# A change to a kernel

A Trainium2 kernel in Tile. Each change is traced through the code before it is run; then its result is given, and at the end why.

## The inputs

The reference program's inputs, by name, type and shape:

~~~text
x: float32 [64, 32, 256]
ctx_1024: float32 [64, 257, 128]
mask_BxS2_bf1: bool [64, 257]
L0_xattn_Wq: float32 [256, 2048]
L0_xattn_Wk: float32 [128, 1024]
L0_xattn_Wv: float32 [128, 1024]
L0_xattn_Wo: float32 [2048, 256]
L0_attn_Wqkv_w: float32 [768, 256]
L0_attn_Wqkv_b: float32 [768]
L0_attn_out_w: float32 [256, 256]
L0_attn_out_b: float32 [256]
L0_ffn_router_w: float32 [64, 256]
L0_ffn_w_gate: float32 [64, 256, 96]
L0_ffn_w_up: float32 [64, 256, 96]
L0_ffn_w_down: float32 [64, 96, 256]
L1_xattn_Wq: float32 [256, 2048]
L1_xattn_Wk: float32 [128, 2048]
L1_xattn_Wv: float32 [128, 2048]
L1_xattn_Wo: float32 [2048, 256]
L1_xattn_gq: float32 [128]
L1_xattn_gk: float32 [128]
L1_attn_wq_codes: float32 [256, 2048]
L1_attn_wq_scales: float32 [8, 2048]
L1_attn_bq: float32 [2048]
L1_attn_wk_codes: float32 [256, 2048]
L1_attn_wk_scales: float32 [8, 2048]
L1_attn_bk: float32 [2048]
L1_attn_wv_codes: float32 [256, 2048]
L1_attn_wv_scales: float32 [8, 2048]
L1_attn_bv: float32 [2048]
L1_attn_wo_codes: float32 [2048, 256]
L1_attn_wo_scales: float32 [64, 256]
L1_attn_bo: float32 [256]
L1_ffn_gate_w: float32 [256, 8]
L1_ffn_fc1_w: float32 [8, 256, 256]
L1_ffn_fc1_b: float32 [8, 256]
L1_ffn_fc2_w: float32 [8, 256, 256]
L1_ffn_fc2_b: float32 [8, 256]
L1_ffn_alpha: float32 [8]
~~~

## The kernel

This version passes the check below. Parts that the changes do not touch are left out, as marked.

~~~python
from contextlib import ExitStack
import concourse.bass as bass
import concourse.tile as tile
from concourse import mybir
from concourse.masks import make_identity
from concourse._compat import with_exitstack
F32 = mybir.dt.float32
FR = mybir.dt.float32r
I32 = mybir.dt.int32
U8 = mybir.dt.uint8
AF = mybir.ActivationFunctionType
ALU = mybir.AluOpType
AX = mybir.AxisListType
PSUM = bass.MemoryType.PSUM
DRAM = bass.MemoryType.DRAM
T, D, B, S = 2048, 256, 64, 32
KV, KVP, CD = 257, 258, 128
H, HD = 16, 128
NT = T // 128
GT = 2
NG = NT // GT
# ... lines 22 to 32 left out
DQ = lambda nc, k: nc.gpsimd if k == "vo" else nc.sync
GB = 10
GS = 4
XTB = 4
LN1 = 1
QNB = 2
PIPE = 5
UXB = 3
EHE = "a"
# ... lines 42 to 49 stand in the diff
KNB = 2
QTAG = "q"
# ... lines 52 to 63 stand in the diff
GA = 6
C1 = (512, 256)
FILL0 = 5
FILLN = 12
RT = "f"
PFH = 2
PFT = 3
RTN = (1, 1, 1, 1)
E, F, CAP = 64, 96, 64
# ... lines 73 to 78 stand in the diff
        nc = self.nc
        self.const = self.pool(ctx, "const", 1)
        self.dram = ctx.enter_context(tc.tile_pool(name="dram", bufs=1, space=DRAM))
        self.ln = self.pool(ctx, "ln", 2)
        self.ident = self.const.tile([128, 128], F32, name="ident")
        make_identity(nc, self.ident)
        self.mhalf = self.const.tile([128, 32], F32, name="mhalf")
        nc.gpsimd.memset(self.mhalf, -0.5)
        self.ccd = None
        self.slots()
        self.over = self.const.tile([1, 1], I32, name="over")
        self.xs = [io["x"]]
        for i, st in enumerate(STAGES):
            if st == "L0_ffn":
                if i:
                    self.xs[i] = self.x3[0][:T, :]
            self.xs.append(out if i == len(STAGES) - 1 else self.dram.tile([T, D], F32, name=f"x{i}"))
    def slots(self):
# ... lines 97 to 100 left out
        self.ybuf1 = [self.dram.tile([n * GN * 2, D], F32, name=f"ybuf1{h}") for h, n in enumerate((GA, NG - GA))]
    def empty(self, pool):
        nc = self.nc
        z = pool.tile([128, 1 + XW], F32, name="empty", bufs=1)
        nc.gpsimd.memset(z, 0.0)
        nc.gpsimd.memset(z[:, 0:1], 16384.0)
        nc.sync.dma_start(z[:, D + 1 : D + 2], self.io["rdum"])
        todo = []
        if "L0_ffn" in STAGES:
            todo += [(self.xbuf[1 + i * 128 : 1 + (i + 1) * 128, :], 1) for i in range(E * CAP // 128)]
            for k in range(2):
                for j in range(2):
                    todo += [(self.x3[k][j * TP + i : j * TP + min(i + 128, TP), :], 1) for i in range(0 if k or j else T, TP, 128)]
        if "L1_ffn" in STAGES:
            for b, a in zip(self.xbuf1, self.ybuf1):
                todo += [(b[1 + i : 129 + i, :], 0) for i in range(0, b.shape[0] - 1, 128)] + [(a[i : i + 128, :], 1) for i in range(0, a.shape[0], 128)]
        def fill(n, after=None):
            if after is not None and todo:
                nc.gpsimd.tensor_scalar(z[:, 1:2], after.bitcast(I32), 0.0, 0.0, ALU.mult, ALU.add)
            for _ in range(min(n, len(todo))):
                d, c = todo.pop(0)
                r, w = d.shape
                nc.sync.dma_start(d, z[:r, c : c + w])
# ... lines 124 to 131 stand in the diff
    def load_x(self, g, nm):
        xt = self.ln.tile([128, GT, D], F32, name=f"xt_{nm}{g}", tag="xt", bufs=XTB)
        self.nc.sync.dma_start(xt, self.src[g * GN : (g + 1) * GN, :].rearrange("(t p) d -> p t d", p=128))
        return xt
# ... lines 136 to 142 stand in the diff
            self.nc.tensor.matmul(out, a, b, start=start and k == 0, stop=stop and k == len(ps) - 1)
    def mm3r(self, out, ks):
        n = len(ks)
        for k, (lh, ll, rh, rl) in enumerate(ks):
            self.nc.tensor.matmul(out, lh, rh, start=k == 0, stop=False)
            self.nc.tensor.matmul(out, ll, rh, start=False, stop=False)
        for k, (lh, ll, rh, rl) in enumerate(ks):
            self.nc.tensor.matmul(out, lh, rl, start=False, stop=k == n - 1)
    def gcopy(self, out, src):
# ... lines 152 to 182 left out
    def layernorm_T(self, xt, nm, pool, bufs=1):
        return self.split_T(self.layernorm_of(xt, nm, pool, bufs), nm, pool, bufs)
    def layernorm_of(self, xt, nm, pool, bufs=1):
        xn = pool.tile([128, GT, D], F32, name=f"xn_{nm}", tag="xn", bufs=bufs)
        self.layernorm(xt, nm, xn)
        return xn
    def split_T(self, xn, nm, pool, bufs=1):
        xh = pool.tile([128, 2, GN], FR, name=f"xh_{nm}", tag="xh", bufs=bufs)
        xl = pool.tile([128, 2, GN], FR, name=f"xl_{nm}", tag="xl", bufs=bufs)
        self.split(xh, xl, self.transposed(nm, xn))
        return xh, xl
    def fold0(self, wp, fp):
        nc, io = self.nc, self.io
        wqk_h = wp.tile([128, 2, H, CD], FR, name="wqk_h")
        wqk_l = wp.tile([128, 2, H, CD], FR, name="wqk_l")
        for h4 in range(4):
            wq = fp.tile([128, 4, D], F32, name=f"f0wq{h4}", tag="f0wq")
            wk = fp.tile([128, 2, CD], F32, name=f"f0wk{h4}", tag="f0wk")
            nc.sync.dma_start(wq, io["L0_WqT"][:, h4 * 4 : h4 * 4 + 4, :])
            nc.sync.dma_start(wk, io["L0_WkT"][:, h4 * 2 : h4 * 2 + 2, :])
            for c in range(2):
                pt = self.psum(f"f0q{h4}{c}", "c")
                for j in range(4):
                    nc.tensor.matmul(pt[:, j * 128 : (j + 1) * 128], wq[:, j, c * 128 : (c + 1) * 128], wk[:, j // 2, :], start=True, stop=True)
# ... lines 207 to 209 left out
    def fold_vo(self, nm, wp, fp, wv_of, wo, tag):
        nc, io = self.nc, self.io
        wvo = tuple(wp.tile([128, H, D], FR, name=f"wvo{nm}_{k}") for k in "hl")
        for h2 in range(8):
# ... lines 214 to 218 left out
            for j in range(2):
                nc.tensor.matmul(pt[:, j * 256 : (j + 1) * 256], v[:, j % v.shape[1], :], o[:, j, :], start=True, stop=True)
# ... lines 221 to 254 left out
    def q_tiles(self, nm, g, f):
        return [tuple(self.xqt.tile([128, 4, 8, 32], FR, name=f"q{k}{nm}{g}{i}{f}", tag="qt" + k, bufs=QTB) for k in "hl")
# ... lines 257 to 262 left out
    def xattn(self, nm, prep, wvo_h, wvo_l, vos, vol=iter(()), more=iter(())):
# ... lines 264 to 267 left out
        for g in range(NG):
            nxt = prep(g + 1) if g + 1 < NG else None
            for i in range(GT):
                self.xattn_tile(nm, g * GT + i, i, cur, nxt, wvo_h, wvo_l, vos, vol)
                for _ in range(MORE):
                    next(more, None)
            cur = nxt
        for _ in more:
            pass
    def xattn_tile(self, nm, t, i, cur, nxt, wvo_h, wvo_l, vos, vol):
        xt, step, softmax = cur
        x, qt = xt[:, i, :], step.qt
        nc, io, pool, late = self.nc, self.io, self.xp, self.xlate
# ... lines 281 to 289 left out
        for j in range(4):
            b = t * 4 + j
            cc = self.xcc.tile([128, 2 * KVP + 4 * CD], FR, name=f"cc{nm}{b}", tag="cc", bufs=CCB)
            cTh, cTl = (cc[:, k * KVP : (k + 1) * KVP] for k in range(2))
            cNh, cNl = (cc[:, 2 * KVP + k * 2 * CD : 2 * KVP + (k + 1) * 2 * CD].rearrange("p (k c) -> p k c", k=2) for k in range(2))
            if nm == "a" or not self.ccd:
# ... lines 296 to 301 left out
                if nm == "a":
                    nc.sync.dma_start(self.ccd[b], cc.bitcast(F32))
            else:
                DQ(nc, 'cc').dma_start(cc.bitcast(F32), self.ccd[b])
# ... lines 306 to 310 left out
            for ch in range(4):
                ps = self.psum(f"s{nm}{b}_{ch}", "a")
                lh, ll = (a[:, j, (ch % 2) * 4 : (ch % 2) * 4 + 4, :].rearrange("p h q -> p (h q)") for a in qt[ch // 2][i])
                self.mm3(ps[:, :KVP], lh, ll, cTh, cTl, True, True)
                f(ch, ps, P[:, ch, :KV], mx[:, ch : ch + 1], sm[:, ch : ch + 1])
# ... lines 316 to 326 left out
            for k in range(2):
                pth = late.tile([128, 512], FR, name=f"pth{nm}{b}{k}", tag="pth", bufs=2)
                ptl = late.tile([128, 512], FR, name=f"ptl{nm}{b}{k}", tag="ptl", bufs=2)
                pts.append((pth, ptl))
# ... lines 331 to 339 left out
            if nxt:
                nxt[1](i * 4 + j)
            for _ in range(VOL):
# ... lines 343 to 357 left out
        for h in range(H):
            self.mm3(y[:, :D], ath[h // 8][:, h % 8, :], atl[h // 8][:, h % 8, :], wvo_h[:, h, :], wvo_l[:, h, :], h == 0, False)
        for h in range(4):
            nc.tensor.matmul(y[:, :D], pm[:, h].rearrange("r b q -> r (b q)"), vo[:, h, :], start=False, stop=h == 3)
        nc.vector.tensor_tensor(x, x, y[:, :D], ALU.add)
        self.store_x(t, x)
    def L0_xattn(self):
        nc, tc = self.nc, self.tc
# ... lines 366 to 372 stand in the diff
                fp = self.pool(e2, "f0", 2, "right")
                wqk_h, wqk_l = self.fold0(wq, fp)
                def wv_of(h2):
                    v = fp.tile([128, 1, CD], F32, name=f"f0wv{h2}", tag="f0wv")
                    nc.sync.dma_start(v, self.io["L0_WvT"][:, h2 : h2 + 1, :])
# ... lines 378 to 385 stand in the diff
                nc.sync.dma_start(mb, self.mbias[b : b + 1, :].broadcast_to([128, KV]))
                def f(ch, ps, P, mx, sm):
                    nc.vector.tensor_tensor_reduce(P, ps[:, :KV], mb, -SCALE, BIG / 128, ALU.add, ALU.min, accum_out=mx)
                    nc.scalar.activation(P, P, AF.Exp, bias=mx, scale=-1.0, accum_out=sm)
                return f
            def prep(g):
                xt = self.load_x(g, "a")
                xh, xl = self.layernorm_T(xt, f"a{g}", self.xp, 2)
                def step(h2):
                    if h2 % 4 == 0:
                        step.qt.append(self.q_tiles("a", g, h2 // 4))
                    pt = self.psum(f"q0{g}{h2}", "c")
                    for i in range(2):
                        for c in range(2):
                            self.mm3(pt[:, i * GN : (i + 1) * GN], wqk_h[:, c, h2 * 2 + i, :], wqk_l[:, c, h2 * 2 + i, :],
                                     xh[:, c, :], xl[:, c, :], c == 0, c == 1)
                    self.q_store(step.qt, h2, pt)
# ... lines 403 to 409 stand in the diff
            self.xattn("a", prep, *self.wvo0, vos, vol, more)
    def load_split(self, pool, tmp, nm, src, shape, he="g", le="g", parts=1, bufs=None, tag="ld_raw"):
        hi = pool.tile(shape, FR, name=nm + "_hi", tag=nm + "_hi", bufs=bufs)
        lo = pool.tile(shape, FR, name=nm + "_lo", tag=nm + "_lo", bufs=bufs)
        step = shape[1] // parts
        for p in range(parts):
            raw = tmp.tile([shape[0], step] + shape[2:], F32, name=f"{nm}_raw{p}", tag=tag)
            sl = slice(p * step, (p + 1) * step)
            self.nc.sync.dma_start(raw, src[:, sl, :])
            self.split(hi[:, sl, :], lo[:, sl, :], raw, he=he, le=le)
        return hi, lo
    def L0_attn(self, es):
        nc, tc, io = self.nc, self.tc, self.io
        AD = 16
        asc = float(1.0 / AD ** 0.5)
        if True:
            wp = self.pool(es, "aw", 1, "right")
            with ExitStack() as e2:
# ... lines 428 to 434 stand in the diff
            mk = wp.tile([128, 8], F32, name="mk8")
            mv = wp.tile([128, 4], F32, name="mk4")
            nc.sync.dma_start(bqk, io["L0a_bqk"])
            nc.sync.dma_start(bv, io["L0a_bv"].broadcast_to([128, D]))
            nc.sync.dma_start(bo, io["L0a_bo"].broadcast_to([128, D]))
            nc.sync.dma_start(mk, io["m_8"])
            nc.sync.dma_start(mv, io["m_4"])
            def group(g):
# ... lines 443 to 454 left out
                for i in range(GT):
# ... lines 456 to 478 left out
                    ps = self.psum(f"as{t}", "a")
                    p3 = ps.rearrange("p (n k) -> p n k", k=32)
# ... lines 481 to 509 left out
                    nc.gpsimd.tensor_tensor(xt[:, i, :], xt[:, i, :], bo, ALU.add)
                    py = self.psum(f"ay{t}", "c")
                    for c in range(2):
                        self.mm3(py[:, :D], ah[:, c, :], al[:, c, :], oh[:, c, :], ol[:, c, :], c == 0, c == 1)
                    nc.vector.tensor_tensor(xt[:, i, :], xt[:, i, :], py[:, :D], ALU.add)
                    self.store_x(t, xt[:, i, :])
                return xt
            return group
    def L0_router(self, es, keep):
# ... lines 519 to 526 stand in the diff
            nc.sync.dma_start(self.off, io["off"])
            nc.sync.dma_start(rtok, io["rtok0"])
            rw = rp.tile([128, 2, E], F32, name="rw")
            nc.sync.dma_start(rw, io["router_T"])
            ecol = rp.tile([128, E], F32, name="ecol")
            nc.sync.dma_start(ecol, io["ecol"].broadcast_to([128, E]))
            ut32 = rp.tile([128, 128], F32, name="ut32")
            nc.sync.dma_start(ut32, io["ut"])
            ut = rp.tile([128, 128], BF, name="ut")
            on = rp.tile([128, 128], BF, name="on")
            nc.vector.tensor_copy(ut, ut32)
            nc.gpsimd.memset(on, 1.0)
            M = rp.tile([128, NT, E], BF, name="M")
            def group(g, xt):
                X = r2.tile([128, GT, XW], F32, name=f"xn_c{g}", tag="xnf")
# ... lines 542 to 544 left out
                xT = r2.tile([128, 2, GN], F32, name=f"xT_c{g}", tag="xTf")
                nc.scalar.copy(xT, self.transposed(f"c{g}", xn, "r"))
                for i in range(GT):
# ... lines 548 to 551 left out
                    l8 = r2.tile([128, 8], F32, name=f"l8{t}", tag="l8")
                    nb = r2.tile([128, 1], F32, name=f"nb{t}", tag="nbr")
                    sm = r2.tile([128, 1], F32, name=f"rs{t}", tag="rsm")
                    s = r2.tile([128, E], F32, name=f"sc{t}", tag="scr")
                    s2 = r2.tile([128, E], F32, name=f"s2{t}", tag="s2r")
                    m8 = r2.tile([128, 8], F32, name=f"m8{t}", tag="m8r")
# ... lines 558 to 569 left out
                    pp = self.psum(f"rp{t}", "r")
# ... lines 571 to 573 left out
                    V = r2.tile([128, E], F32, name=f"V{t}", tag="Vr")
                    pe = r2.tile([128, E], F32, name=f"pe{t}", tag="per")
                    d8 = r2.tile([128, 8], F32, name=f"d8{t}", tag="d8r")
                    si = r2.tile([128, 8], F32, name=f"si{t}", tag="sir")
                    sii = r2.tile([128, 8], I32, name=f"sii{t}", tag="siir")
# ... lines 579 to 583 left out
                    nc.vector.tensor_tensor(sii, si, d8, ALU.add)
                    for k in range(8):
                        d = nc.gpsimd.indirect_dma_start(
                            xbuf, bass.IndirectOffsetOnAxis(ap=sii[:, k : k + 1].bitcast(mybir.dt.uint32), axis=0), X[:, i, :], None,
                            bounds_check=E * CAP, oob_is_err=False)
                        tc.declare_no_dep(d.ins, group="scatter", reason="each row is one token's")
                        tc.add_to_no_dep_group("scatter", d.ins)
            return group
    def L0_experts(self, es):
# ... lines 593 to 599 stand in the diff
                nc.sync.dma_start(wgu, io["w_gu"][:, e4 * 4 : e4 * 4 + 4])
                nc.sync.dma_start(wd, io["w_down"][:, e4 * 4 : e4 * 4 + 4])
                xb = r2.tile([128, 2, XW], F32, name=f"xb{e4}", tag="xb")
                ri = r2.tile([128, 2], I32, name=f"ri{e4}", tag="ri")
                ws = r2.tile([128, 2], F32, name=f"ws{e4}", tag="ws")
                nc.sync.dma_start(xb, xbuf[1 + e4 * 256 : 1 + (e4 + 1) * 256, :].rearrange("(n p) d -> p n d", p=128))
                nc.gpsimd.tensor_scalar(ri, xb[:, :, D], self.off, 1.0, ALU.add, ALU.mult)
                for j in range(2):
                    js = slice(j * 64, j * 64 + 64)
                    e0 = D + 1 + e4 * 4 + j
                    self.gcopy(ws[js], xb[js].rearrange("p n w -> p (n w)")[:, e0 : e0 + XW + 3 : XW + 2])
                yb = r2.tile([128, 2, D], F32, name=f"yb{e4}", tag="yb")
                xbT = r2.tile([128, 2, 2, 128], F32, name=f"xbT{e4}", tag="xbT")
# ... lines 613 to 624 left out
                hm = r2.tile([128, 2, F], F32, name=f"hm{e4}", tag="hm")
# ... lines 626 to 630 left out
                hT = r2.tile([F, 2, 128], F32, name=f"hT{e4}", tag="hT")
                nc.vector.tensor_copy(hT.rearrange("p n s -> p (n s)"), ph[:F, :256])
                py = self.psum(f"py{e4}", "c")
                for n in range(2):
                    for j in range(2):
                        nc.tensor.matmul(py[j * 64 : j * 64 + 64, n * 256 : (n + 1) * 256], hT[:, n, j * 64 : j * 64 + 64],
                                         wd[:, n * 2 + j, :], start=True, stop=True)
# ... lines 638 to 642 left out
    def L0_sum(self, pool, g):
        nc = self.nc
        xt = self.load_x(g, "c2")
        rows = lambda x, r0: x[r0 + g * GN : r0 + (g + 1) * GN, :].rearrange("(t p) d -> p t d", p=128)
        for k, src in enumerate((rows(self.x3[0], TP), rows(self.x3[1], 0), rows(self.x3[1], TP))):
# ... lines 648 to 708 left out
    def fold1(self, wk, w1, fp):
        nc, io = self.nc, self.io
        self.wk1 = (wk.tile([128, H, CD], FR, name="wk1_h"), wk.tile([128, H, CD], FR, name="wk1_l"))
        self.wq1 = self.dram.tile([8, 128, 2, 2, 256], F32, name="wq1")
        gg = w1.tile([128, 2], F32, name="gg")
        nc.sync.dma_start(gg, io["L1_g"])
        nc.vector.tensor_tensor(gg[:, 0:1], gg[:, 0:1], gg[:, 1:2], ALU.mult)
        for h2 in range(8):
            sl = slice(h2 * 2, h2 * 2 + 2)
            qr = fp.tile([128, 2, 256], F32, name=f"qr1{h2}", tag="qr1")
            qs = fp.tile([128, 2, 2, 256], F32, name=f"qs1{h2}", tag="qs1")
            nc.sync.dma_start(qr, io["L1_Wq"][:, :, h2 * 256 : (h2 + 1) * 256])
            self.split(qs[:, 0].bitcast(FR), qs[:, 1], qr, he="g", le="g")
            nc.sync.dma_start(self.wq1[h2], qs)
            kr = fp.tile([128, 2, CD], F32, name=f"kr1{h2}", tag="kr1")
            nc.sync.dma_start(kr, io["L1_WkT"][:, sl, :])
            nc.gpsimd.tensor_scalar(kr, kr, gg[:, 0:1], 1.0, ALU.mult, ALU.mult)
            self.split(self.wk1[0][:, sl, :], self.wk1[1][:, sl, :], kr, he="g", le="g")
        def wv_of(h2):
            v = fp.tile([128, 2, CD], F32, name=f"f1wv{h2}", tag="f1wv")
            nc.sync.dma_start(v, io["L1_WvT"][:, h2 * 2 : h2 * 2 + 2, :])
            return v
        self.wvo1 = self.fold_vo("1", w1, fp, wv_of, "L1_Wo", "r")
        self.vos1 = self.dram.tile([B, 4, 3, 4 * D], F32, name="vosd")
        for _ in self.vo_last("d", self.vos1, fp, *self.wvo1, "r"):
            pass
    def L1_xattn(self, source):
# ... lines 736 to 747 stand in the diff
            wkh, wkl = self.wk1
            def softmax_of(qn):
                def softmax(b):
                    kn = self.xlate.tile([128, 4, KVP], F32, name=f"kn{b}", tag="kn", bufs=KNB)
                    k0 = b * KV
                    while k0 < (b + 1) * KV:
                        nb, o = k0 // 1024, k0 % 1024
                        n = min((b + 1) * KV - k0, 1024 - o)
                        for hh in range(4):
                            src = self.knd[nb].rearrange("(c hh) k -> hh c k", hh=4)[hh : hh + 1, :, o : o + n]
                            DQ(nc, "kn").dma_start(kn[hh * 32 : (hh + 1) * 32, :, k0 - b * KV : k0 - b * KV + n],
                                              src.broadcast_to([32, 4, n]))
                        k0 += n
                    def f(ch, ps, P, mx, sm):
                        nc.vector.tensor_tensor_reduce(P, ps[:, :KV], kn[:, ch, :KV], qn[:, ch, b % 8 : b % 8 + 1], -BIG, ALU.mult, ALU.max,
                                                       accum_out=mx)
                        nb = xp.tile([128, 1], F32, name=f"nb1{b}{ch}", tag="nb", bufs=4)
# ... lines 765 to 771 left out
            def prep(g):
                xt = xts.pop(g)
                xh, xl = self.layernorm_T(xt, f"d{g}", xe, LN1)
                qn = xp.tile([128, 4, 8], F32, name=f"qn{g}", tag="qn")
                def step(h2):
                    if h2 % 4 == 0:
                        step.qt.append(self.q_tiles("d", g, h2 // 4))
                    if g + 1 < NG and h2 == 0:
                        xts[g + 1] = source(g + 1)
                    wq = xe.tile([128, 2, 2, 256], FR, name=f"wq{g}{h2}", tag="wq")
                    DQ(nc, 'wq').dma_start(wq.bitcast(F32), self.wq1[h2])
                    pq = self.psum(f"q1{g}{h2}", QTAG)
                    for j in range(2):
                        hs = slice(j * HD, (j + 1) * HD)
                        for c in range(2):
                            self.mm3(pq[:, j * GN : (j + 1) * GN], wq[:, 0, c, hs], wq[:, 1, c, hs], xh[:, c, :], xl[:, c, :], c == 0, c == 1)
                    qh = xe.tile([128, 2, GN], FR, name=f"qnh{g}{h2}", tag="qnh", bufs=QNB)
                    ql = xe.tile([128, 2, GN], FR, name=f"qnl{g}{h2}", tag="qnl", bufs=QNB)
                    sq = xe.tile([128, 8, 2, 32], F32, name=f"sq1{g}{h2}", tag="sq1", bufs=QNB)
# ... lines 791 to 807 left out
    def L1_attn_weights(self, pool):
        nc, io = self.nc, self.io
        self.wd = {(nm, h4): self.dram.tile([128, 2, 512], F32, name=f"wd{nm}{h4}") for nm in "qkvo" for h4 in range(4)}
        bad = pool.tile([128, 32], F32, name="bad", bufs=1)
        n = 0
        for h4 in range(4):
            for nm in "qkvo":
                for c in range(2):
                    co = pool.tile([128, 512], F32, name=f"co{nm}{h4}{c}", tag="co")
                    sc = pool.tile([128, 512], F32, name=f"sc{nm}{h4}{c}", tag="sc")
                    hi = pool.tile([128, 512], FR, name=f"hi{nm}{h4}{c}", tag="hi")
                    src = [io[f"L1a_{nm}{k}"] for k in "cs"]
                    if nm == "o":
                        h = h4 * 4 + c * 2
                        src = [a[:, h : h + 2, :].rearrange("p h d -> p (h d)") for a in src]
                    else:
                        src = [a[:, c, h4 * 512 : (h4 + 1) * 512] for a in src]
                    nc.sync.dma_start(co, src[0])
                    for r in range(4):
                        nc.sync.dma_start(sc[r * 32 : (r + 1) * 32], src[1][r : r + 1].broadcast_to([32, 512]))
                    nc.gpsimd.tensor_tensor(co, co, sc, ALU.mult)
                    nc.sync.dma_start(self.wd[nm, h4][:, c, :], co)
                    self.gcopy(hi, co)
                    if BADE == "v":
                        nc.vector.scalar_tensor_tensor(sc, co, 1.0, hi.bitcast(F32), ALU.mult, ALU.not_equal, accum_out=bad[:, n : n + 1])
                    else:
                        nc.gpsimd.tensor_tensor(sc, co, hi.bitcast(F32), ALU.subtract)
                        nc.scalar.activation(sc, sc, AF.Abs, accum_out=bad[:, n : n + 1])
                    n += 1
                    yield
        b1 = pool.tile([128, 1], F32, name="bad1", bufs=1)
        on = pool.tile([128, 1], F32, name="bado", bufs=1)
        nc.vector.tensor_reduce(b1, bad, AX.X, ALU.add)
        nc.vector.tensor_scalar(b1, b1, 0.0, None, ALU.not_equal)
        nc.gpsimd.memset(on, 1.0)
        pt = self.psum("pbad", "c")
        nc.tensor.matmul(pt[0:1, 0:1], b1, on, start=True, stop=True)
        self.inexact = self.const.tile([1, 1], F32, name="inexact")
        nc.vector.tensor_copy(self.inexact, pt[0:1, 0:1])
    def L1_attn(self, exact, ffn=None, fill=iter(())):
# ... lines 848 to 861 stand in the diff
            nxt = xt, self.layernorm_T(xt, "e0", aq)
            W, bv = {}, []
            for h4 in range(4):
                for nm in "qkvo":
                    if nm == "o":
                        bv.append((wp if h4 else wq).tile([128, 512], F32, name=f"bv1{h4}"))
                        nc.sync.dma_start(bv[h4], io["L1a_bv"][:, h4 * 512 : (h4 + 1) * 512].broadcast_to([128, 512]))
                    src = self.wd[nm, h4]
                    hi = (wq if h4 == 0 and nm != "o" else wp).tile([128, 2, 512], FR, name=f"m{nm}h{h4}")
# ... lines 871 to 873 left out
                    else:
                        lo = wp.tile([128, 2, 512], FR, name=f"m{nm}l{h4}")
# ... lines 876 to 881 left out
            bo = a0.tile([128, D], F32, name="bo1", bufs=1)
            nc.sync.dma_start(bo, io["L1a_bo"].broadcast_to([128, D]))
            rg = self.L1_router(wp, rp) if ffn else None
            PTb = [wp.tile([128, GT, 4, 4, 32], F32, name=f"PTb{i}") for i in range(2)]
# ... lines 886 to 888 left out
            route = iter(())
            for g in range(NG):
                self.group = g
                xt, (xh, xl) = nxt
                py = [self.psum(f"my{g}{i}", "b") for i in range(GT)]
                for i in range(GT):
                    nc.gpsimd.tensor_tensor(xt[:, i, :], xt[:, i, :], bo, ALU.add)
                for h4 in range(4):
                    if h4 == PFH and g + 1 < NG:
                        x_ = self.load_x(g + 1, "e")
                        xn_ = self.layernorm_of(x_, f"e{g + 1}", aq)
                    if h4 == PFT and g + 1 < NG:
                        nxt = x_, self.split_T(xn_, f"e{g + 1}", aq)
                    for _ in range(RTN[h4]):
                        next(route, None)
                    qk = {}
                    for r, nm in enumerate("qk"):
                        wh, wl = W[nm, h4]
                        t = aq.tile([128, 4, GN], F32, name=f"m{nm}{g}{h4}", tag=f"m{nm}T")
                        qk[nm] = t
                        for j2 in range(2):
                            pt = self.psum(f"mq{nm}{g}{h4}{j2}", "c")
                            for j in range(2):
                                h = h4 * 4 + j2 * 2 + j
                                for c in range(2):
                                    hs = (j2 * 2 + j) * HD
                                    self.mm3(pt[:, j * GN : (j + 1) * GN], wh[:, c, hs : hs + HD], wl and wl[:, c, hs : hs + HD],
                                             xh[:, c, :], xl[:, c, :], c == 0, c == 1)
                                nc.scalar.activation(t[:, j2 * 2 + j, :], pt[:, j * GN : (j + 1) * GN], AF.Identity, bias=bb[:, r, h : h + 1])
                    v = ap.tile([128, GT, 512], F32, name=f"mv{g}{h4}", tag="mvv")
                    wh, wl = W["v", h4]
                    for i in range(GT):
                        ts = slice(i * 128, (i + 1) * 128)
                        pv = self.psum(f"mv{g}{h4}{i}", "c")
                        for c in range(2):
                            self.mm3(pv, xh[:, c, ts], xl[:, c, ts], wh[:, c, :], wl and wl[:, c, :], c == 0, c == 1)
                        nc.vector.tensor_tensor(v[:, i, :], pv, bv[h4], ALU.add)
                    ps = self.psum(f"ms{g}{h4}", "a")
                    p4 = ps[:, :256].rearrange("p (i h k) -> p i h k", i=GT, h=4)
                    for i in range(GT):
                        for b in range(4):
                            for j in range(4):
                                ts = slice(i * 128 + b * 32, i * 128 + b * 32 + 32)
                                nc.tensor.matmul(p4[b * 32 : (b + 1) * 32, i, j, :], qk["q"][:, j, ts], qk["k"][:, j, ts], start=True, stop=True,
                                                 tile_position=(0, b * 32))
                    p3 = ps[:, :256].rearrange("p (n k) -> p n k", k=32)
                    mx = ap.tile([128, 8], F32, name=f"mmx{g}{h4}", tag="mmx")
                    sm = ap.tile([128, 8], F32, name=f"msm{g}{h4}", tag="msm")
                    P = a0.tile([128, 8, 32], F32, name=f"mP{g}{h4}", tag="mP")
                    PT = a0.tile([128, GT, 4, 32], F32, name=f"mPT{g}{h4}", tag="mPT")
# ... lines 939 to 962 left out
                    for _ in range(FPS):
# ... lines 964 to 968 left out
                for _ in route:
# ... lines 970 to 972 left out
            for _ in route:
                pass
    def L1_router(self, wp, ap):
# ... lines 976 to 978 left out
        gw = wp.tile([128, 2, NE], F32, name="gw")
        al = wp.tile([128, NE], F32, name="al8")
        ecol = wp.tile([128, 2, NE], F32, name="ecol1")
        rtok = wp.tile([128, NT, 2], F32, name="rtok")
        ut32 = wp.tile([128, 128], F32, name="ut132")
        ut = wp.tile([128, 128], BF, name="ut1")
        on = wp.tile([128, 128], BF, name="on1")
        M = wp.tile([128, NT, NE], BF, name="M1")
        ov = wp.tile([1, 2, NE], F32, name="ov")
# ... lines 988 to 994 left out
        def group(g, xt):
# ... lines 996 to 1002 left out
            for i in range(GT):
# ... lines 1004 to 1051 left out
                if t == u1 - 1:
# ... lines 1053 to 1056 left out
                    if hf:
                        os_ = wp.tile([1, 1], F32, name="os")
# ... lines 1059 to 1061 left out
    def expert_weights(self, e, pool, tmp, tag, bufs, he="g", le="g"):
        nc, io = self.nc, self.io
        raw = tmp.tile([128, 4, D], F32, name=f"er{tag}{e}", tag="eraw")
# ... lines 1065 to 1074 left out
    def expert(self, hf, e, W, up, tags, uxb=None):
# ... lines 1076 to 1080 left out
        xb = up.tile([128, NM, D + 1], F32, name=f"ux{nm}", tag="ux", bufs=uxb)[:, :N]
        nc.sync.dma_start(xb, self.xbuf1[hf][1 + e * C : 1 + (e + 1) * C, :].rearrange("(n p) d -> p n d", p=128))
        ri = up.tile([128, NM], I32, name=f"ui{nm}", tag="ui")[:, :N]
        nc.vector.tensor_copy(ri, xb[:, :, 0])
        xh = up.tile([128, 2, NM * 128], FR, name=f"uh{nm}", tag="uh")[:, :, :C]
        xl = up.tile([128, 2, NM * 128], FR, name=f"ul{nm}", tag="ul")[:, :, :C]
# ... lines 1087 to 1093 left out
        hf_ = up.tile([128, 2, NM * 128], F32, name=f"uf{nm}", tag="uf")[:, :, :C]
        hh = up.tile([128, 2, NM * 128], FR, name=f"uhh{nm}", tag="uhh")[:, :, :C]
        hl = up.tile([128, 2, NM * 128], FR, name=f"uhl{nm}", tag="uhl")[:, :, :C]
# ... lines 1097 to 1105 left out
        y = up.tile([128, NM, D], F32, name=f"uy{nm}", tag="uy")[:, :N]
        for n0 in range(0, N, 2):
            py = self.psum(f"uy{nm}{n0}", tags[2])
            m = min(2, N - n0)
            for n in range(n0, n0 + m):
                ns = slice(n * 128, (n + 1) * 128)
                ps = [(h[:, k, ns], w[:, 2 + k, :]) for h, w in ((hh, wh), (hh, wl), (hl, wh)) for k in range(2)]
                for k, (a, b) in enumerate(ps):
# ... lines 1114 to 1116 left out
            for n in range(n0, n0 + m):
                d = nc.gpsimd.indirect_dma_start(
                    self.ybuf1[hf], bass.IndirectOffsetOnAxis(ap=ri[:, n : n + 1].bitcast(mybir.dt.uint32), axis=0), y[:, n, :], None,
                    bounds_check=self.ybuf1[hf].shape[0] - 1, oob_is_err=False)
# ... lines 1121 to 1123 left out
    def L1_combine(self, up, g):
        nc = self.nc
        hf, r0 = g // GA, g % GA * GN * 2
        xt = self.load_x(g, "g")
        Y = up.tile([128, GT, 2, D], F32, name=f"Y{g}", tag="Y")
# ... lines 1129 to 1135 left out
    def L1_attn_ffn(self):
        nc, io = self.nc, self.io
        NE = 8
        with ExitStack() as es:
            kp = self.pool(es, "fk", 1, "right")
# ... lines 1141 to 1145 left out
            fp = self.pool(es, "fu", 1, "right")
            def fill():
                for e in range(nr):
                    W[e] = self.expert_weights(e, kp, fp, "r", nr)
                    yield
                while self.group <= GA:
                    yield
                for e in range(NE - nf, NE):
                    yield from self.expert(0, e, lambda e=e: self.expert_weights(e, fp, fp, "s", 1), fp, "fff")
            f = fill()
# ... lines 1156 to 1168 stand in the diff
                    return W[e]
                last = iter(())
                for hf, e in order + [(2, 0)]:
                    if hf < 2:
                        cur = self.expert(hf, e, lambda e=e: weights(e), up, "fgy", UXB)
                        for _ in range(PIPE):
                            next(cur)
                    for _ in last:
                        pass
                    last = cur
                    if hf == 1 and e >= 2 and e - 2 < GA:
                        self.L1_combine(up, e - 2)
                for g in range(GA, NG):
                    self.L1_combine(up, g)
    def L1_ffn(self):
        nc, tc, io = self.nc, self.tc, self.io
# ... lines 1185 to 1191 stand in the diff
            W2 = [self.load_split(wp, ap, f"fc2_{e}", io["fc2"][:, e], [128, 2, D], he="g", le="g") for e in range(NE)]
            gw = wp.tile([128, 2, NE], F32, name="gw")
            b1 = wp.tile([128, NE, 2], F32, name="b1")
            b2 = wp.tile([NE, D], F32, name="b2")
            al = wp.tile([128, NE], F32, name="al8")
            nc.sync.dma_start(gw, io["gate"])
            nc.sync.dma_start(b1, io["fc1_b"])
            nc.sync.dma_start(b2, io["fc2_b"])
            nc.sync.dma_start(al, io["alpha"].broadcast_to([128, NE]))
            for g in range(NG):
# ... lines 1202 to 1259 left out
                        t = g * GT + i
                        nc.vector.scalar_tensor_tensor(xt[:, i, :], py[:, i * D : (i + 1) * D], cb[:, i, e : e + 1], xt[:, i, :],
                                                       ALU.mult, ALU.add)
                for i in range(GT):
                    self.store_x(g * GT + i, xt[:, i, :])
    def run(self):
        self.xattn_setup()
        if "L0_xattn" in STAGES:
# ... lines 1268 to 1274 stand in the diff
                self.L1_xattn(source)
            elif "L0_ffn" in STAGES:
                self.stage("L0_ffn")
                for g in range(NG):
                    xt = source(g)
                    for i in range(GT):
                        self.store_x(g * GT + i, xt[:, i, :])
# ... lines 1282 to 1289 stand in the diff
            else:
                self.L1_attn(True)
                self.nc.vector.tensor_copy(self.over, self.inexact)
            rv = self.nc.values_load(self.over, min_val=0, max_val=1 << 20)
            with self.tc.If(rv > 0):
                self.L1_attn(False)
                if "L1_ffn" in STAGES:
                    self.L1_ffn()
        elif "L1_ffn" in STAGES:
            self.L1_ffn()
    def middle(self, es):
        attn, ffn, xattn = (n in STAGES for n in ("L0_attn", "L0_ffn", "L1_xattn"))
        wk = self.pool(es, "wk", 1)
        w1 = self.pool(es, "w1", 1)
# ... lines 1304 to 1312 stand in the diff
                if ffn:
                    rg = self.L0_router(e3, w1)
                for g in range(NG):
                    if attn:
                        xt = ag(g)
                    elif ffn:
                        self.stage("L0_ffn")
                        xt = self.load_x(g, "c")
                        self.nc.sync.dma_start(self.x3[0][g * GN : (g + 1) * GN, :].rearrange("(t p) d -> p t d", p=128), xt)
                    if ffn:
                        rg(g, xt)
            with ExitStack() as e3:
# ... lines 1325 to 1331 stand in the diff
            self.stage("L1_xattn")
            if ffn:
                self.src = self.x3[0][:T, :]
            r = self.L0_sum(gp, g) if ffn else self.load_x(g, "d")
            if xattn:
                self.stage("L1_xattn")
            return r
        return source
# ... lines 1340 to 1396 left out
def build(arrays):
    import concourse.bacc as bacc
    nc = bacc.Bacc("TRN2", target_bir_lowering=False, num_devices=1)
    io = {k: nc.dram_tensor(f"in_{k}_dram", a.shape, mybir.dt.from_np(a.dtype), kind="ExternalInput").ap()
          for k, a in arrays.items()}
# ... lines 1402 to 1405 left out
def kernel(**inputs):
    import numpy as np
    from concourse.bass_utils import run_bass_kernel_spmd
    arrays = layout({k: np.asarray(v) for k, v in inputs.items()})
    nc = build(arrays)
    r = run_bass_kernel_spmd(nc, [{f"in_{k}_dram": a for k, a in arrays.items()}], core_ids=[0])
    return r.results[0]["out_0_dram"]
~~~

## The check

Each version is built for the chip and then run in the instruction-level simulator with its race detector on. The run must end, and the outputs must be finite and agree with the reference within bounds. A version can fail by a data race, a semaphore race, a deadlock, NaN or inf, wrong values, a read of memory that it has not written, or a refusal by the build. The simulator fills memory that was never written with NaN and refuses most reads of bytes that still belong to an earlier tile. Tile gives a tile its slot at its first write; tiles of one tag take their slots in the order in which the code first writes them, while other ready work may be reordered; a deadlock over slots is found when the kernel is built. The race detector takes semaphore waits and drains, with what follows from them, as order. Queue order serves between TensorE's matmuls and transposes, except in the row-tile case below; on another engine it does not order a compute instruction's write after an earlier compute instruction's read, whatever the distance. It also counts as data races, when nothing orders them, two engines on one PSUM bank and 32-partition quadrant, reads included; two matmuls from different row tiles of one tiling mode into one bank and quadrant; and two Pool instructions in which different Q7 cores both read or both write the same 16 partitions, the cores being counted from each operand's start partition. A wait on an engine's compute instruction covers its earlier compute instructions. Most reads of SBUF or PSUM bytes last written under another tensor's name are refused, padding included.

## Change 1, to the kernel above

~~~diff
--- before.py
+++ after.py
@@ -42,8 +42,8 @@
 ELE = "v"
 CCB = 4
 NBE = lambda nc: nc.vector
-BANKS0 = {"a": 3, "b": 2, "c": 3}
-BANKS1 = {"c": 2, "q": 2, "a": 2, "b": 2}
+BANKS0 = "aaabbccc"
+BANKS1 = "ccqqaabb"
 PN = "c"
 ATB = 2
 VOL = 2
@@ -52,12 +52,12 @@
 PTAG = "q"
 YTAG = "c"
 XTAG = "c"
-BANKSB = {"c": 2, "a": 1, "b": 1, "r": 1, "k": 3}
+BANKSB = "ccabrkkk"
 NORM = {"a": "avav", "d": "avav"}
 KN_MODE = lambda n, q: "AAAAB"[(n * 4 + q) % 5]
 REB = 3
-BANKSE = {"a": 2, "c": 2, "f": 2, "b": 2}
-BANKSF = {"f": 2, "g": 2, "y": 4}
+BANKSE = "aacccfbb"
+BANKSF = "ffggyyyy"
 NF = 3
 NR = 2
 FPS = 2
@@ -73,6 +73,14 @@
 XW = D + 1 + E
 TP = T + CAP
 STAGES = ("L0_xattn", "L0_attn", "L0_ffn", "L1_xattn", "L1_attn", "L1_ffn")
+class Tags:
+    def __init__(self, k, es, name, bufs, side):
+        self.k, self.es, self.name, self.bufs, self.side, self.pools = k, es, name, bufs, side, {}
+    def tile(self, shape, dtype, name, tag=None, bufs=None):
+        t = tag or name
+        if t not in self.pools:
+            self.pools[t] = self.k.pool(self.es, f"{self.name}_{t}", bufs or self.bufs, self.side)
+        return self.pools[t].tile(shape, dtype, name=name, tag=t)
 class K:
     def __init__(self, ctx, tc, io, out):
         self.ctx, self.tc, self.nc, self.io = ctx, tc, tc.nc, io
@@ -124,8 +132,12 @@
         return fill
     def pool(self, es, name, bufs, side="left"):
         return es.enter_context(self.tc.tile_pool(name=name, bufs=bufs, side=side, reuse_waits="tile"))
-    def banks(self, es, name, **tags):
-        self.ps = {t: es.enter_context(self.tc.tile_pool(name=f"ps{name}{t}", bufs=n, space=PSUM, reuse_waits="tile")) for t, n in tags.items()}
+    def tags(self, es, name, bufs, side="left"):
+        return Tags(self, es, name, bufs, side)
+    def banks(self, es, name, tags):
+        self.ps = {t: [0] for t in tags}
+        for i, t in enumerate(tags):
+            self.ps[t].append(es.enter_context(self.tc.tile_pool(name=f"ps{name}{i}", bufs=1, space=PSUM, reuse_waits="tile")))
     def stage(self, nm):
         i = STAGES.index(nm)
         self.src, self.dst = self.xs[i], self.xs[i + 1]
@@ -136,7 +148,9 @@
     def store_x(self, t, x):
         self.nc.sync.dma_start(self.dst[t * 128 : (t + 1) * 128, :], x)
     def psum(self, name, tag):
-        return self.ps[tag].tile([128, 512], F32, name=name, tag=tag)
+        r = self.ps[tag]
+        r[0] = r[0] % (len(r) - 1) + 1
+        return r[r[0]].tile([128, 512], F32, name=name, tag=tag)
     def mm3(self, out, lh, ll, rh, rl, start, stop):
         ps = [(lh, rh)] + ([(lh, rl)] if rl is not None else []) + ([(ll, rh)] if ll is not None else [])
         for k, (a, b) in enumerate(ps):
@@ -366,7 +380,7 @@
         self.stage("L0_xattn")
         self.ccd = [self.dram.tile([128, 2 * KVP + 4 * CD], F32, name=f"ccd{b}") for b in range(B)]
         with ExitStack() as es:
-            self.banks(es, "a", **BANKS0)
+            self.banks(es, "a", BANKS0)
             self.w0 = self.pool(es, "w0", 1)
             wq = self.pool(es, "wqk", 1, "right")
             with ExitStack() as e2:
@@ -378,8 +392,8 @@
                     return v
                 self.mask_bias(fp)
                 self.wvo0 = self.fold_vo("0", self.w0, fp, wv_of, "L0_Wo", "b")
-            self.xp = self.pool(es, "xp", 2)
-            self.xlate = self.pool(es, "xq", 2)
+            self.xp = self.tags(es, "xp", 2)
+            self.xlate = self.tags(es, "xq", 2)
             self.xqt = self.xcc = self.xp
             def softmax(b):
                 mb = self.xp.tile([128, KV], F32, name=f"mb0{b}", tag="mb", bufs=2)
@@ -403,7 +417,7 @@
                 step.qt = []
                 return xt, step, softmax
             self.fill = self.empty(self.xlate)
-            wd = self.pool(es, "wd", 2, "right")
+            wd = self.tags(es, "wd", 2, "right")
             vos = self.dram.tile([B, 4, 3, 4 * D], F32, name="vosa")
             vol = self.vo_last("a", vos, wd, *self.wvo0, "c")
             more = self.L1_attn_weights(wd) if "L1_attn" in STAGES else iter(())
@@ -428,7 +442,7 @@
                 tmp = self.pool(e2, "awt", 2, "right")
                 wh, wl = self.load_split(wp, tmp, "L0a_W", io["L0a_W"], [128, 2, 3 * D], parts=2)
                 oh, ol = self.load_split(wp, tmp, "L0a_O", io["L0a_O"], [128, 2, D])
-            ap = self.pool(es, "ap", 2, "right")
+            ap = self.tags(es, "ap", 2, "right")
             bqk = wp.tile([128, 4], F32, name="bqk")
             bv = wp.tile([128, D], F32, name="bv0")
             bo = wp.tile([128, D], F32, name="bo0")
@@ -519,8 +533,8 @@
         nc, tc, io = self.nc, self.tc, self.io
         BF = mybir.dt.bfloat16
         if True:
-            rp = self.pool(es, "rp", 1, "right")
-            r2 = self.pool(es, "r2", 2, "right")
+            rp = self.tags(es, "rp", 1, "right")
+            r2 = self.tags(es, "r2", 2, "right")
             xbuf = self.xbuf
             self.off = keep.tile([128, 1], F32, name="off")
             rtok = rp.tile([128, NT], F32, name="rtok0")
@@ -593,7 +607,7 @@
         nc, tc, io = self.nc, self.tc, self.io
         xbuf = self.xbuf
         if True:
-            r2 = self.pool(es, "re", REB, "right")
+            r2 = self.tags(es, "re", REB, "right")
             for e4 in range(E // 4):
                 wgu = r2.tile([128, 4, 2, 2 * F], F32, name=f"wgu{e4}", tag="wgu")
                 wd = r2.tile([F, 4, D], F32, name=f"wd{e4}", tag="wd")
@@ -736,12 +750,12 @@
         nc, tc, io = self.nc, self.tc, self.io
         self.stage("L1_xattn")
         with ExitStack() as es:
-            self.banks(es, "d", **BANKS1)
-            self.xlate = self.pool(es, "xq1", 2)
-            self.xp = self.pool(es, "xp1", 2)
-            self.xqt = self.pool(es, "xt1", 2, "right")
-            self.xcc = self.pool(es, "xc1", 2, "right")
-            xe = self.pool(es, "xe1", 2, "right")
+            self.banks(es, "d", BANKS1)
+            self.xlate = self.tags(es, "xq1", 2)
+            self.xp = self.tags(es, "xp1", 2)
+            self.xqt = self.tags(es, "xt1", 2, "right")
+            self.xcc = self.tags(es, "xc1", 2, "right")
+            xe = self.tags(es, "xe1", 2, "right")
             xp = self.xp
             ones = xp.tile([128, 2], F32, name="ones", bufs=1)
             nc.gpsimd.memset(ones, 1.0)
@@ -848,14 +862,14 @@
         nc, tc, io = self.nc, self.tc, self.io
         self.stage("L1_attn")
         with ExitStack() as es:
-            self.banks(es, "e", **BANKSE)
-            wq = self.pool(es, "mw0", 1)
-            wp = self.pool(es, "mw", 1)
-            rp = self.pool(es, "mr", 2)
+            self.banks(es, "e", BANKSE)
+            wq = self.tags(es, "mw0", 1)
+            wp = self.tags(es, "mw", 1)
+            rp = self.tags(es, "mr", 2)
             bufs = 2 if exact else 1
-            a0 = self.pool(es, "mp0", bufs, "right")
-            aq = self.pool(es, "mpq", bufs, "right")
-            ap = self.pool(es, "mp", bufs, "right")
+            a0 = self.tags(es, "mp0", bufs, "right")
+            aq = self.tags(es, "mpq", bufs, "right")
+            ap = self.tags(es, "mp", bufs, "right")
             bb = wq.tile([128, 2, H], F32, name="bb")
             nc.sync.dma_start(bb, io["L1a_b"])
             xt = self.load_x(0, "e")
@@ -1156,13 +1170,13 @@
             self.L1_attn(True, True, f)
             self.stage("L1_ffn")
             with ExitStack() as e2:
-                self.banks(e2, "f", **BANKSF)
-                tmp = self.pool(e2, "ft", 2)
-                up = self.pool(e2, "up", 2)
+                self.banks(e2, "f", BANKSF)
+                tmp = self.tags(e2, "ft", 2)
+                up = self.tags(e2, "up", 2)
                 for _ in f:
                     pass
                 order = [(0, e) for e in range(NE - nf)] + [(1, e) for e in range(NE)]
-                wp = self.pool(e2, "fw", 1)
+                wp = self.tags(e2, "fw", 1)
                 def weights(e):
                     if e not in W:
                         W[e] = self.expert_weights(e, wp, tmp, f"p{e}", 1, he=EHE, le=ELE)
@@ -1185,7 +1199,7 @@
         NE = 8
         self.stage("L1_ffn")
         with ExitStack() as es:
-            self.banks(es, "f", a=3, b=2, c=3)
+            self.banks(es, "f", "aaabbccc")
             wp = self.pool(es, "gw", 1)
             ap = self.pool(es, "gp", 2)
             W1 = [self.load_split(wp, ap, f"fc1_{e}", io["fc1"][:, e], [128, 2, D], he="g", le="g") for e in range(NE)]
@@ -1268,7 +1282,7 @@
             self.L0_xattn()
         else:
             with ExitStack() as es:
-                self.empty(self.pool(es, "rp", 1, "right"))(1000)
+                self.empty(self.tags(es, "rp", 1, "right"))(1000)
         with ExitStack() as es:
             source = self.middle(es)
             if "L1_xattn" in STAGES:
@@ -1282,8 +1296,8 @@
         if "L1_attn" in STAGES:
             if "L0_xattn" not in STAGES:
                 with ExitStack() as es:
-                    self.banks(es, "w", c=2)
-                    for _ in self.L1_attn_weights(self.pool(es, "wd", 2, "right")):
+                    self.banks(es, "w", "cc")
+                    for _ in self.L1_attn_weights(self.tags(es, "wd", 2, "right")):
                         pass
             if "L1_ffn" in STAGES:
                 self.L1_attn_ffn()
@@ -1304,9 +1318,9 @@
         if ffn:
             gp = self.pool(es, "G", 2)
         with ExitStack() as e2:
-            self.banks(e2, "b", **BANKSB)
+            self.banks(e2, "b", BANKSB)
             if xattn:
-                kn = self.pool(e2, "kn", 2)
+                kn = self.tags(e2, "kn", 2)
             with ExitStack() as e3:
                 if attn:
                     ag = self.L0_attn(e3)
@@ -1325,7 +1339,7 @@
                 if ffn:
                     self.L0_experts(e3)
                 if xattn:
-                    self.fold1(wk, w1, self.pool(e3, "f1", 2, "right"))
+                    self.fold1(wk, w1, self.tags(e3, "f1", 2, "right"))
             if xattn:
                 self.knorm(kn)
         def source(g):
~~~

### Trace

1. Hunks, in order.
- `BANKS0`, `BANKS1`, `BANKSB`, `BANKSE`, `BANKSF` become strings. Counts are unchanged except `BANKSE`: c goes 2 to 3, f goes 2 to 1.
- New class `Tags`: one pool per tag, created at the first `tile()` call of that tag and entered on the ExitStack `es` at that moment.
- `banks`: one PSUM pool of `bufs=1` per letter. `psum`: round-robin in Python over the pools of the tag.
- `L0_xattn`: `xp`, `xlate` (left) and `wd` (right) become `Tags`.
- `L0_attn`: `ap`. `L0_router`: `rp`, `r2`. `L0_experts`: `r2`. All right side.
- `L1_xattn`: five pools. `L1_attn`: six pools. `L1_attn_ffn`: `tmp`, `up`, `wp` on `e2`; `kp` and `fp` stay plain pools.
- `L1_ffn` and `run`: string arguments; in `run` the `rp` and `wd` pools also become `Tags`.
- `middle`: `kn` on `e2` (left) and `f1` on `e3` (right) become `Tags`.
No compute instruction, DMA or index is added or removed.

2. The round-robin. For "aaabbccc", `self.ps["a"] = [0, p0, p1, p2]`. First call: `0 % 3 + 1 = 1`, then 2, then 3, then `3 % 3 + 1 = 1`. For a single bank, `r[0] % 1 + 1 = 1` every time. The index never reaches 0 or passes the end. Each of the five strings and "aaabbccc" has 8 letters, and a `[128, 512]` F32 tile is 2 KiB per partition, so each set fills exactly the 8 banks that the Trainium skill, "PSUM — Partial Sum Buffer", gives per partition.

3. Does a fixed bank create a slot cycle? A tile now waits for the release of the tile n calls earlier in its tag, where before it took any free slot. In `L1_attn`, `py = [self.psum(f"my{g}{i}", "b") for i in range(GT)]` takes pools 6 and 7 for g=0, again for g=1 and for g=7. Each waits on the previous group's tile in that pool, which two slots forced before as well. Tag c in one h4 trip: four `mq` tiles and two `mv` tiles are printed, each evacuated directly by `nc.scalar.activation` or `nc.vector.tensor_tensor`. Over three banks they run 1,2,3,1,2,3, and every reader precedes the tile three calls later. In `xattn_tile`, tag a takes `s{b}_{ch}` for ch 0..3, each read by `f(ch, ps, ...)` inside the same trip. A long-lived tile such as `y` could block a later tile bound to its bank, but the `y` allocation (lines 343 to 357) is left out. Its printed writes, the `mm3` over h and the matmuls of `pm` with `vo`, and its reader, the add into `x`, have no `psum` call between them.

4. Tag f with one bank. Users: `self.expert(0, e, ..., fp, "fff")` and probably the router through `RT = "f"`. Both are generators interleaved in program order. A deadlock could come from one f tile that stays live across a `yield` while the other generator writes a second f tile, or from two f tiles live together in `expert`. The printed part, `py = self.psum(f"uy{nm}{n0}", tags[2])`, is one tile per n0 trip, written, evacuated, then scattered from `y`. With C1 = (512, 256), N is 4 for hf=0, so n0 is 0 and 2, sequential. The earlier matmuls of `expert` (among lines 1087 to 1105) and the router body (1004 to 1051) are left out, so the yield positions are not visible. The printed lines show no overlap; the question stays open as a possible deadlock.

5. Row tiles. The Trainium skill, "PSUM — Partial Sum Buffer", forbids different row tiles in one bank at once. The printed matmuls with `tile_position=(0, b * 32)` are column tiles in row 0, and the operands of the other printed matmuls start in row 0 too. Two live tiles still never share a pool slot, so successive tiles in one bank remain ordered by release.

6. The `Tags.tile` signature is `(shape, dtype, name, tag=None, bufs=None)`. Every printed call on a converted pool passes `name=`, with at most `tag` and `bufs`. `z = pool.tile(..., name="empty", bufs=1)` gets a pool of 1. `xb = up.tile(..., tag="ux", bufs=uxb)` gets `UXB = 3` on the `Tags` object `up`, and the plain `fp` for the fill experts. `load_split` is called in print only with plain pools. `bufs` is fixed at the first call of a tag; `kn` (KNB), `qt` (QTB), `cc` (CCB), `xn/xh/xl` (2, LN1, 1) use one constant per `Tags` object.

7. Default tags. With no tag, `t = name`. `bv1{h4}`, `m{nm}h{h4}`, `PTb{i}` have distinct names, so each receives its own pool and stays resident. Does a repeated name collide? `rtok0`, `rw`, `ecol`, `ut32`, `ut`, `on`, `M` in `rp` are distinct; `ecol1`, `ut132`, `ut1`, `on1`, `M1`, `ov`, `os` in `wp` are distinct too. `os` is made under `if t == u1 - 1` and `if hf`, once. Pool names such as `mw0_bb` are created twice, in `L1_attn(True)` and `L1_attn(False)`, with the first closed before the second opens.

8. Pool nesting. Lazy creation changes when pools open, so is any pool opened on an outer stack while an inner one on the same side is open? In `L0_xattn` the inner `e2` closes before `xp` exists, and everything later enters `es`. In `middle`, `kn` is on `e2` but first used in `self.knorm(kn)`, after both `e3` blocks close; `ap`, `rp`, `r2` share one `e3`. In `L1_attn_ffn` the generator `f` uses plain `kp` and `fp`, opened before `L1_attn`. `tmp`, `up`, `wp` all enter `e2`. `L1_xattn` pools all enter one `es`, and `source` uses the plain `gp`. Each ExitStack closes in reverse order of entry, so nesting holds on both sides.

9. SBUF size. A tag held bufs slots inside a shared pool and now holds the same slots in its own pool; the sum per stage does not grow. `kn` now opens after the right-side pools close, which lowers the peak in `middle`. Tile shapes in the left-out lines prevent a byte total.

10. Reads of foreign bytes. Addresses move, but every tile is written under the same name by the same instructions. Most reads of padding or of an unwritten part would have been refused under any layout, and no read is moved. `PTb` initialisation (lines 886 to 888) is untouched.

11. Weighing. No fault is certain from the printed lines. The riskiest item is the single f bank shared by interleaved generators, a possible build-time deadlock; the printed use, `py = self.psum(f"uy{nm}{n0}", tags[2])`, is closed within its trip. Second is a builder refusal over many small pools or a mismatched keyword in a hidden call. Races are unlikely because Tile still orders slot reuse by release. The forecast is a pass, with deadlock as the main alternative.

Verdict before the run: it passes the check (chance of passing: 62 in 100).

### Result

The version deadlocked.

~~~text
DeadlockException: Deadlock detected!
Tile ebs6_32356 (needed by I-32359, InstDMACopy from kernel.py::1084) is waiting for a slot of tag 'ebs' of pool 'fu' (bufs=1); all of that tag's slots are held by ebs5_31746.
Tile xt_e4_29009 (needed by I-29010, InstDMACopy from kernel.py::146) is waiting for a slot of tag 'xt' of pool 'ln' (bufs=4); all of that tag's slots are held by xt_e0_26416, xt_e1_26942, xt_e2_27566, xt_e3_28302.
Tile ers7_32666 (needed by I-32670, InstDMACopy from kernel.py::1082) is waiting for a slot of tag 'eraw' of pool 'fu' (bufs=1); all of that tag's slots are held by ers6_32353.
Tile xh_e1_27098 (needed by I-27105, InstTensorCopy from kernel.py::170) is waiting for a slot of tag 'xh' of pool 'mpq_xh' (bufs=1); all of that tag's slots are held by xh_e0_26437.
Tile mqk030_27131 (needed by I-27132, InstMatmult from kernel.py::157) is waiting for a slot of tag 'c' of pool 'pse3' (bufs=1); all of that tag's slots are held by pT_e1_27100.
Tile ehs6_32354 (needed by I-32360, InstTensorScalarPtr from kernel.py::166) is waiting for a slot of tag 'ehs' of pool 'fu' (bufs=1); all of that tag's slots are held by ehs5_31744.
If the tiles on a line above must be live at the same time, raise bufs= for their tag or give some of them another tag.
  line 1424, in kernel: nc = build(arrays)
  line 1417, in build: with tile.TileContext(nc, schedule_with_timeline_sim=True) as tc:
~~~

## Trying a fix

`mqk030` waits for `pse3`, held by `pT_e1`; `xh_e1` waits for `mpq_xh`, whose one slot `xh_e0` holds. At `h4 == PFT`, `split_T` for group 1 runs before group 0's last q, k and v matmuls, which still read `xh_e0`. `pT_e1` cannot be evacuated before them. Tag c then runs `pT_e1`, `mqq030`, `mqq031`, `mqk030`: with three banks in rotation, the fourth call returns to the first's bank. The rotation in `psum` set this off; the former pool gave any free slot. Step 3 left `pT` out of its count. A repair must put the split after the last reader of `xh_e0`. Moving it behind the v loop does so at no SBUF cost, unlike second `xh` and `xl` slots. No other printed prefetch shows the slip.

~~~diff
--- before.py
+++ after.py
@@ -912,6 +912,4 @@
                         x_ = self.load_x(g + 1, "e")
                         xn_ = self.layernorm_of(x_, f"e{g + 1}", aq)
-                    if h4 == PFT and g + 1 < NG:
-                        nxt = x_, self.split_T(xn_, f"e{g + 1}", aq)
                     for _ in range(RTN[h4]):
                         next(route, None)
@@ -938,4 +936,6 @@
                             self.mm3(pv, xh[:, c, ts], xl[:, c, ts], wh[:, c, :], wl and wl[:, c, :], c == 0, c == 1)
                         nc.vector.tensor_tensor(v[:, i, :], pv, bv[h4], ALU.add)
+                    if h4 == PFT and g + 1 < NG:
+                        nxt = x_, self.split_T(xn_, f"e{g + 1}", aq)
                     ps = self.psum(f"ms{g}{h4}", "a")
                     p4 = ps[:, :256].rearrange("p (i h k) -> p i h k", i=GT, h=4)
~~~

Every printed reader of `xh_e0` and `xl_e0` now precedes `pT_e1`, so its evacuation waits only on earlier code and the bank comes free. No tile or slot is added. The main risk is a second deadlock that this one hid: the single f bank, likely shared by the router and the fill experts, is written only later, and its yields lie in left-out lines. The lines 939 to 962 likely do not read `xh`. A pass is the more likely end. Chance of passing: 72 in 100.

The patched version passed the check.

The run confirms that moving the split cures the fault for the check, with the rotation, three c banks and one f bank kept; the version was not run on a chip. It gives up the transposes' place ahead of the last q, k and v matmuls. "A repair must put the split after the last reader" is too strong: second `xh` and `xl` slots would be another way, not tried here, if SBUF allows. That lines 939 to 962 do not read `xh` was a guess.

## Why change 1 failed

A `bufs=1` slot passes on only after its holder's last reader, as the code and the message show. A tile bound to one bank therefore waits for that bank's holder even while another bank of its tag is free. The original kernel has the same early `split_T`, but its c pool shared two slots, so later tiles cycled through the free one. The build stops here: the waits are circular.

On a chip. The build stops while the instructions are being ordered, so no program exists and nothing reaches a chip.

The trace in hindsight. Step 3 asked the right question and closed it on an incomplete count: "four `mq` tiles and two `mv` tiles are printed … every reader precedes the tile three calls later". That treats them as the c tiles of every trip and does not visit `if h4 == PFT and g + 1 < NG`.

The printed `split_T` reads `self.transposed(nm, xn)` into an `xh` with `bufs=1`, while `mm3(..., xh[:, c, :], ...)` below still reads the old `xh`. Six calls over three banks reach every bank, so the transposed tile's bank comes up before its reader can run. The default tag of `transposed` is left out, but the message shows `pT_e1` in a slot of tag c. Step 6 recorded the 1 for `xn/xh/xl` without linking it to step 3.

Step 4 left the single f bank open as a possible deadlock, and step 11 ranked it as the main risk. The patched version keeps "aacccfbb" with one f bank and passes, so that is no fault in this check.

To carry over. When a shared PSUM pool becomes a fixed round-robin of one-slot pools, list every `psum` call of the tag, those inside helpers and prefetch branches included. For each tile whose reader waits on another slot, check whether a later call returning to its bank is needed to free that slot.
